# A change to a kernel

A Trainium2 kernel in raw Bass. Each change is traced through the code before it is run; then its result is given, and at the end why.

## The inputs

The reference program's inputs, by name, type and shape:

~~~text
L0_attn_x: float32 [4, 1024, 128]
L0_attn_w_kv_down: float32 [128, 128]
L0_attn_w_kv_up: float32 [128, 2048]
L0_attn_w_q: float32 [128, 1024]
L0_attn_w_out: float32 [1024, 128]
L0_ffn_w_gate: float32 [352, 128]
L0_ffn_w_up: float32 [352, 128]
L0_ffn_w_down: float32 [128, 352]
L1_attn_wq: float32 [128, 128]
L1_attn_bq: float32 [128]
L1_attn_wk: float32 [128, 128]
L1_attn_bk: float32 [128]
L1_attn_wv: float32 [128, 128]
L1_attn_bv: float32 [128]
L1_attn_wo: float32 [128, 128]
L1_attn_bo: float32 [128]
L1_attn_rel_bias: float32 [32, 16]
L1_ffn_W1: float32 [512, 128]
L1_ffn_b1: float32 [512]
L1_ffn_W2: float32 [128, 512]
L1_ffn_b2: float32 [128]
~~~

## The kernel

This version passes the check below. Parts that the changes do not touch are left out, as marked.

~~~python
from contextlib import ExitStack
import concourse.bass as bass
from concourse import mybir
F32 = mybir.dt.float32
F32R = mybir.dt.float32r
BF16 = mybir.dt.bfloat16
I32 = mybir.dt.int32
ALU = mybir.AluOpType
ACT = mybir.ActivationFunctionType
AX = mybir.AxisListType
ds = bass.ds
P = 128
RING = 3
SLOT = 1024
BANK = 512
FP4_BLOCK = 16
NEG = -1e30
def two_layers(nc, x, w_kv_down, w_kv_up, w_q, w_out, w_gate, w_up, w_down,
               wq1, bq1, wk1, bk1, wv1, bv1, wo1, bo1, rel_bias, W1, b1, W2, b2, onehot, out):
    B, T, C = x.shape
    TILES = B * T // P
    TPB = T // P
    HD = w_q.shape[1]
    PAIRS = HD // P
    HS = 64
    I = w_gate.shape[0]
    IC = [(0, P), (P, P), (2 * P, I - 2 * P)]
    EPS = 1e-5
    with ExitStack() as ctx:
        def sb(name, shape, dt=F32, pool=ctx):
            return pool.enter_context(nc.sbuf_tensor(name, shape, dt))
        def psum(name, shape, dt=F32):
            return ctx.enter_context(nc.psum_tensor(name, shape, dt))
        def sem(name):
            return ctx.enter_context(nc.semaphore(name))
        slot = [psum(f"slot{s}", [P, SLOT]) for s in range(3)]
        tbank = [slot[2][:, 0:BANK], slot[2][:, BANK:SLOT]]
        yspace = psum("yspace", [P, SLOT])
        ybank = [yspace[:, 0:BANK], yspace[:, BANK:SLOT]]
# ... lines 40 to 46 stand in the diff
            s0 = lambda name, shape, dt=F32: sb(name, shape, dt, L0)
            latT = s0("latT", [P, TILES * P])
            xqT = s0("xqT", [C, TILES * P])
            wq_all = s0("wq_all", [C, HD])
            wkv_all = s0("wkv_all", [P, 2 * HD])
# ... lines 52 to 58 stand in the diff
                xn_tok = sa("xn_tok", [P, TILES, C])
                xq_tok = sa("xq_tok", [P, T])
                tmp_u = sa("tmp_u", [P, T])
                tmp_e = sa("tmp_e", [P, T])
                tmp_s = sa("tmp_s", [P, T])
                stat = sa("stat", [P, 6, TILES])
                blk = sa("blk", [P, 4, T // FP4_BLOCK])
                wkd = sa("wkd", [C, P])
                wgu_raw = sa("wgu_raw", [P, 6, C])
                wd_raw = sa("wd_raw", [P, I])
                x_in = [sem(f"x_in{b}") for b in range(B)]
                w_in = sem("w_in")
                wgu_clear = sem("wgu_clear")
                gu_in = sem("gu_in")
                pool_ready = sem("pool_ready")
                ln_step = sem("ln_step")
                sq_done = sem("sq_done")
# ... lines 76 to 80 left out
                banks = [slot[0][:, 0:BANK], slot[0][:, BANK:], slot[1][:, 0:BANK], slot[1][:, BANK:],
# ... lines 82 to 91 left out
                def fp4(dve, src, dst, nblk, done):
                    n = nblk * FP4_BLOCK
                    v = lambda a: a.rearrange("p (k j) -> p k j", j=FP4_BLOCK)
                    wide = lambda a: a.unsqueeze(2).broadcast_to([P, nblk, FP4_BLOCK])
                    amax, scale, rs, inv = (blk[:, r, 0:nblk] for r in range(4))
                    fp4_steps(dve, v(src), v(dst), v(tmp_u[:, 0:n]), tmp_e[:, 0:n], tmp_u[:, 0:n], tmp_s[:, 0:n],
                              v(tmp_s[:, 0:n]), amax, scale, rs, inv, wide, q_step, lambda k: done + k)
                    return done + FP4_OPS
                @blockA.sync
                def _(sp):
                    for b in range(B):
                        sp.dma_start(x_tok[:, b * TPB:(b + 1) * TPB, :], x_v[:, b * TPB:(b + 1) * TPB, :]).then_inc(x_in[b], 16)
                    sp.dma_start(wkd[:, :], w_kv_down).then_inc(w_in, 16)
                    sp.dma_start(wq_all[:, :], w_q).then_inc(w_in, 16)
                    sp.dma_start(wkv_all[:, :], w_kv_up).then_inc(w_in, 16)
                    sp.dma_start(wo_all[:, :, :], w_out.rearrange("(g r) n -> r g n", r=P)).then_inc(w_in, 16)
                    sp.wait_ge(w_in, 64)
                @blockA.gpsimd
# ... lines 110 to 124 stand in the diff
                    def quantise(b):
                        dve.wait_ge(ln_step, LN_FIRST + 2 * (b + 1))
                        if b:
                            dve.wait_ge(grp_full, 6 * b)
                        q[0] = fp4(dve, xn_tok[:, b * TPB:(b + 1) * TPB, :].rearrange("p t c -> p (t c)"), xq_tok[:, :], T // FP4_BLOCK, q[0])
                    layer_norm_vector(nc, dve, x_tok, xn_tok, sqbuf, stat, (B, TPB, C), ln_step, sq_done, std_done, x_in, quantise)
                    q = q[0]
                    dve.wait_ge(gu_in, 96)
                    q = fp4(dve, wgu_raw[:, :, :].rearrange("p k c -> p (k c)"), wgu_raw[:, :, :].rearrange("p k c -> p (k c)"), 6 * C // FP4_BLOCK, q)
                    q = fp4(dve, wd_raw[:, :], wd_raw[:, :], I // FP4_BLOCK, q)
                @blockA.scalar
                def _(act):
                    act.wait_ge(wgu_clear, 1)
                    for i, w in enumerate((w_gate, w_up)):
                        act.dma_start(wgu_raw[:, 3 * i:3 * i + 2, :], w[0:2 * P, :].rearrange("(k p) c -> p k c", p=P)).then_inc(gu_in, 16)
# ... lines 140 to 146 stand in the diff
                        act.wait_ge(grp_full, g + 1)
                        at = b * T + h * BANK
                        if kind == "down":
                            nc.scalar.activation(wdT[:, 0:2, :], bank[:, 0:2 * P].rearrange("p (k c) -> p k c", c=C), ACT.Copy)
                            nc.scalar.activation(wdT[0:IC[2][1], 2, :], bank[0:IC[2][1], 2 * P:3 * P], ACT.Copy).then_inc(grp_free, 1)
                        elif kind in ("gate", "up"):
                            o = 0 if kind == "gate" else I
                            nc.scalar.activation(wguT[:, o:o + I], bank[:, 0:I], ACT.Copy).then_inc(grp_free, 1)
                        else:
                            dst = {"xn": xnT, "lat": latT, "xq": xqT}[kind]
# ... lines 157 to 163 stand in the diff
                        if g >= 8:
                            pe.wait_ge(grp_free, g - 7)
                        if kind == "xn":
                            pe.wait_ge(ln_step, LN_FIRST + 2 * (b + 1))
                            for j in range(4):
                                last = nc.tensor.transpose(bank[:, j * P:(j + 1) * P], xn_tok[:, b * TPB + 4 * h + j, :], ident[:, :])
                        elif kind == "lat":
                            pe.wait_ge(grp_free, g - 1)
                            last = nc.tensor.matmul(bank, wkd[:, :], xnT[:, b * T + h * BANK:b * T + (h + 1) * BANK], start=True, stop=True)
                        elif kind == "xq":
                            pe.wait_ge(q_step, FP4_OPS * (b + 1))
                            for j in range(4):
                                t = 4 * h + j
                                last = nc.tensor.transpose(bank[:, j * P:(j + 1) * P], xq_tok[:, t * C:(t + 1) * C], ident[:, :])
                        elif kind in ("gate", "up"):
                            pe.wait_ge(q_step, FP4_OPS * (B + 1))
                            for j, (o, n) in enumerate(IC):
                                last = nc.tensor.transpose(bank[:, o:o + n], wgu_raw[0:n, (0 if kind == "gate" else 3) + j, :], ident[0:n, 0:n])
                        else:
                            pe.wait_ge(q_step, FP4_OPS * (B + 2))
                            for j, (o, n) in enumerate(IC):
                                last = nc.tensor.transpose(bank[0:n, j * P:(j + 1) * P], wd_raw[:, o:o + n], ident[:, :])
                        last.then_inc(grp_full, 1)
            Bx = ExitStack()
            with Bx:
                sB = lambda name, shape, dt=F32: sb(name, shape, dt, Bx)
                PT_BUFS = 3
# ... lines 191 to 199 stand in the diff
                r_sb = sB("r_sb", [P, T])
                y_sb = sB("y_sb", [P, T])
                negmax = sB("negmax", [P, TPB, 2])
                sums = sB("sums", [P, TPB, 2])
                rsum = sB("rsum", [P, TPB, 2])
                rwide = sB("rwide", [P, TPB * P])
                eg = sB("eg", [P, I])
                gu = sB("gu", [P, 2, I])
                hb = sB("hb", [P, I])
                hu = sB("hu", [P, I])
                he = sB("he", [P, I])
                ht = sB("ht", [P, I])
                hblk = sB("hblk", [P, 4, I // FP4_BLOCK])
                hqT = sB("hqT", [P, 3, P])
                full = [sem(f"slot_full{s}") for s in range(RING)]
                free = [sem(f"slot_free{s}") for s in range(RING)]
                pv_done = sem("pv_done")
                staged_in = sem("staged_in")
                staged_out = sem("staged_out")
                ys_full = sem("ys_full")
# ... lines 220 to 228 stand in the diff
                h_step = sem("h_step")
                recip_step = sem("recip_step")
                TQ, TK, TV, TGU = range(4)
                TS = 4
                NS = 2 * TPB
                NS1 = NS // 2
                t_items = [(c, kt) for c in (1, 0) for kt in range(4 * c + 4)]
                NT = len(t_items)
# ... lines 237 to 243 stand in the diff
                order = [("s", n) for n in range(NS1)]
                for m in range(NT):
                    order += [("s", n) for n in c0_tiles(m)] + [("t", m)] + ["r"] * (m == R_AFTER) + ["h"] * (m == HT_AFTER)
                order = [task for task in order if task not in [("s", n) for n in Y_TILES]]
                at = {task: TS + k for k, task in enumerate(order)}
                t_task = [at["t", m] for m in range(NT)]
                TR, THT, TDN = at["r"], at["h"], TS + len(order)
                TO = TDN + 1
                assert s_before(INVERT_AT) == NS - NS1 and max(Y_TILES) < NS1 + S_LEAD
                PER = (TO + 1) // RING
# ... lines 254 to 260 stand in the diff
                FREE0 = FULL0 = Y0 = YS0 = 1
                PV0 = PT_BUFS
                def freed(eng, it, n):
                    eng.wait_ge(free[n % RING], FREE0 + it * PER + n // RING + 1)
                def filled(eng, it, n):
                    eng.wait_ge(full[n % RING], FULL0 + it * PER + n // RING + 1)
                def score_space(n):
                    if n in Y_TILES:
                        return yspace, ys_full, ys_free
                    return slot[at["s", n] % RING], full[at["s", n] % RING], free[at["s", n] % RING]
                def score_filled(eng, it, n):
                    if n in Y_TILES:
                        eng.wait_ge(ys_full, it * len(Y_TILES) + Y_TILES.index(n) + 1)
                    else:
                        filled(eng, it, at["s", n])
                def score_freed(eng, it, n):
                    if n in Y_TILES:
                        eng.wait_ge(ys_free, YS0 + it * len(Y_TILES) + Y_TILES.index(n) + 1)
                    else:
                        freed(eng, it, at["s", n])
                def p_at(i, k, w=P):
                    o = P * i * (i + 1) // 2 + P * k
                    return slice(o, o + w)
# ... lines 284 to 287 left out
                def ffn_ops(dve, it):
# ... lines 289 to 293 left out
                    def s1():
                        freed(dve, it, TGU)
# ... lines 296 to 309 left out
                def copy_probT(eng, it, m, copy):
# ... lines 311 to 313 left out
                    filled(eng, it, n)
                    eng.wait_ge(pv_done, PV0 + it * NT + m - PT_BUFS + 1)
                    copy(probT[m % PT_BUFS][:, :, j0:BANK],
                         slot[n % RING][:, :].rearrange("p (a t) -> p a t", a=2)[:, :, j0:BANK]).then_inc(free[n % RING], 1)
                blockB = Bx.enter_context(nc.Block())
                @blockB.gpsimd
                def _(pool):
                    nc.gpsimd.tensor_scalar(wq_all[:, :], wq_all[:, :], HS ** -0.5, None, ALU.mult).then_inc(wq_scaled, 1)
                    pool.wait_ge(wq_scaled, 1)
                    def body(b, g, it):
                        pool.wait_ge(proj_done, it + 1)
# ... lines 325 to 333 left out
                def _(pe):
                    pe.nop().then_inc(proj_done, 1)
                    for s in range(RING):
                        pe.nop().then_inc(full[s], 1)
                    for _ in range(PV0):
                        pe.nop().then_inc(pv_done, 1)
                    def body(b, g, it):
                        def claim(n):
                            pe.wait_ge(free[n % RING], FREE0 + it * PER + n // RING)
                            return slot[n % RING]
                        pe.wait_ge(staged_in, it + 1)
                        ps = claim(TQ)
                        for h in range(2):
                            last = nc.tensor.matmul(ps[:, h * BANK:(h + 1) * BANK], wq_s[:, :], xnT[:, ds(b * T + h * BANK, BANK)], start=True, stop=True)
                        last.then_inc(full[TQ % RING], 1)
                        ps = claim(TK)
                        for h in range(2):
                            last = nc.tensor.matmul(ps[:, h * BANK:(h + 1) * BANK], wk_s[:, :], lat_s[:, h * BANK:(h + 1) * BANK], start=True, stop=True)
                        last.then_inc(full[TK % RING], 1)
                        ps = claim(TV)
                        for k in range(TPB):
                            last = nc.tensor.matmul(ps[:, k * P:(k + 1) * P], lat_s[:, k * P:(k + 1) * P], wv_s[:, :], start=True, stop=True)
                        last.then_inc(full[TV % RING], 1)
                        ps = claim(TGU)
# ... lines 358 to 384 stand in the diff
                            ps = claim(t_task[m])
                            for a in range(2):
                                for j in range(max(kt - 4 * c, 0), 4):
                                    last = nc.tensor.transpose(ps[:, a * BANK + j * P:a * BANK + (j + 1) * P], prob[a][:, p_at(4 * c + j, kt)], ident[:, :])
                            last.then_inc(full[t_task[m] % RING], 1)
                        def product(m):
                            c, kt = t_items[m]
                            j0 = max(kt - 4 * c, 0) * P
                            if m == 0:
                                score_freed(pe, it, Y_TILES[-1])
                            freed(pe, it, t_task[m])
                            for a in range(2):
                                last = nc.tensor.matmul(ybank[c][a * HS:(a + 1) * HS, j0:BANK], v_sb[:, kt, a * HS:(a + 1) * HS],
                                                        probT[m % PT_BUFS][:, a, j0:BANK], start=(kt == 0), stop=(kt == 4 * c + 3),
# ... lines 399 to 405 stand in the diff
                            turned(m)
                            if m == R_AFTER:
                                pe.wait_ge(recip_done, it + 1)
                                ps = claim(TR)
                                for j in range(TPB):
                                    last = nc.tensor.transpose(ps[:, j * P:(j + 1) * P], rwide[:, j * P:(j + 1) * P], ident[:, :])
                                last.then_inc(full[TR % RING], 1)
                            if m == HT_AFTER:
                                pe.wait_ge(h_step, it * H_OPS + H_OPS)
                                ps = claim(THT)
                                for j, (o, n) in enumerate(IC):
                                    last = nc.tensor.transpose(ps[0:n, j * P:(j + 1) * P], hb[:, o:o + n], ident[:, :])
                                last.then_inc(full[THT % RING], 1)
                            if m >= LAG:
                                product(m - LAG)
                        for m in range(NT - LAG, NT):
                            product(m)
                        freed(pe, it, THT)
                        ps = claim(TDN)
                        for j, (o, n) in enumerate(IC):
                            last = nc.tensor.matmul(ps[:, 0:C], hqT[0:n, j, :], wdT[0:n, j, :], start=(j == 0), stop=(j == 2))
                        last.then_inc(full[TDN % RING], 1)
                        pe.wait_ge(staged_out, it + 1)
                        ps = claim(TO)
                        for c in (1, 0):
                            pe.wait_ge(y_done, Y0 + 2 * it + 2 - c)
                            for t in range(4 * c, 4 * c + 4):
                                last = nc.tensor.matmul(ps[:, t * P:(t + 1) * P], y_sb[:, t * P:(t + 1) * P], wo_s[:, :], start=True, stop=True)
                        last.then_inc(full[TO % RING], 1)
                    turns(pe, body)
                @blockB.scalar
                def _(act):
                    for s in range(RING):
                        act.nop().then_inc(free[s], 1)
                    act.nop().then_inc(ys_free, 1)
# ... lines 441 to 456 stand in the diff
                        gu_ps = slot[TGU % RING][:, :].rearrange("p (k c) -> p k c", c=BANK)
                        nc.scalar.activation(eg[:, :], gu_ps[:, 0, 0:I], ACT.Exp, scale=-1.0)
                        frees(nc.scalar.activation(gu[:, :, :], gu_ps[:, :, 0:I], ACT.Copy), TGU)
                        def exponentials(n):
                            i, a = s_order[n]
                            act.wait_ge(neg_ready, it * NS + n + 1)
                            w = (i + 1) * P
                            ps, _, tile_free = score_space(n)
                            nc.scalar.activation(prob[a][:, p_at(i, 0, w)], ps[:, 0:w], ACT.Exp, bias=negmax[:, i, a:a + 1],
                                                 accum_out=sums[:, i, a:a + 1]).then_inc(tile_free, 1)
                        for n in range(NS1):
                            exponentials(n)
                        for m in range(NT):
                            for n in c0_tiles(m):
                                exponentials(n)
                            if m not in DVE_ITEMS:
                                copy_probT(act, it, m, lambda out, src: nc.scalar.activation(out, src, ACT.Copy))
                            if m == R_AFTER:
                                filled(act, it, TR)
                                frees(nc.scalar.activation(r_sb[:, :], slot[TR % RING][:, :], ACT.Copy), TR)
                            if m == HT_AFTER:
                                filled(act, it, THT)
                                ps = slot[THT % RING]
                                nc.scalar.activation(hqT[:, 0:2, :], ps[:, 0:2 * P].rearrange("p (k c) -> p k c", c=P), ACT.Copy)
                                frees(nc.scalar.activation(hqT[0:IC[2][1], 2, :], ps[0:IC[2][1], 2 * P:3 * P], ACT.Copy), THT)
                    turns(act, body)
                @blockB.vector
# ... lines 484 to 504 stand in the diff
                            score_filled(dve, it, n)
                            nc.vector.tensor_reduce(negmax[:, i, a:a + 1], score_space(n)[0][:, 0:(i + 1) * P], AX.X, ALU.max,
                                                    negate=True).then_inc(neg_ready, 1)
                        def invert():
                            score_freed(dve, it, NS - 1)
                            nc.vector.reciprocal(rsum[:, :, :], sums[:, :, :]).then_inc(recip_step, 1)
                            dve.wait_ge(recip_step, it + 1)
                            nc.vector.tensor_copy(rwide[:, :].rearrange("p (k d) -> p k d", d=HS),
                                                  rsum[:, :, :].rearrange("p i a -> p (i a)").unsqueeze(2).broadcast_to([P, NS, HS])
                                                  ).then_inc(recip_done, 1)
                        def normalise(c):
                            nc.vector.tensor_tensor(y_sb[:, c * BANK:(c + 1) * BANK], ybank[c][:, :], r_sb[:, c * BANK:(c + 1) * BANK], ALU.mult).then_inc(y_done, 1)
                        for n in range(NS1):
                            maxima(n)
                        for m in range(NT):
                            for n in c0_tiles(m):
# ... lines 521 to 527 left out
                            if m == HT_AFTER:
                                freed(dve, it, TR)
# ... lines 530 to 533 left out
                        filled(dve, it, TDN)
                        dve.wait_ge(free[TO % RING], FREE0 + it * PER)
                        xt = x_tok[:, ds(it, 1), :].rearrange("p a c -> p (a c)")
                        nc.vector.tensor_tensor(xt, slot[TDN % RING][:, 0:C], xt, ALU.add)\
                            .then_inc(free[TDN % RING], 1)
                        filled(dve, it, TO)
                        freed(dve, it, TDN)
                        xt = x_tok[:, ds(b * TPB, TPB), :]
                        nc.vector.tensor_tensor(xt, slot[TO % RING][:, :].rearrange("p (t c) -> p t c", c=C), xt, ALU.add)\
                            .then_inc(free[TO % RING], 1)
# ... lines 544 to 557 left out
        with L1:
            s1 = lambda name, shape, dt=F32: sb(name, shape, dt, L1)
# ... lines 560 to 567 left out
            with Cx:
                sc = lambda name, shape, dt=F32: sb(name, shape, dt, Cx)
# ... lines 570 to 629 left out
                banks = [slot[0][:, 0:BANK], slot[0][:, BANK:], slot[1][:, 0:BANK], slot[1][:, BANK:],
# ... lines 631 to 640 left out
                GI = {g: n for n, g in enumerate(groups)}
# ... lines 642 to 644 left out
                def _(sp):
                    for i, w in enumerate((wq1, wk1, wv1, wo1)):
# ... lines 647 to 666 left out
                    for b in range(B):
                        for m, (hi, lo) in enumerate(((q_hi, q_lo), (k_hi, k_lo))):
# ... lines 669 to 680 left out
                def _(pool):
# ... lines 682 to 687 left out
                    nc.gpsimd.affine_select(out=flip[:, :], in_=flip[:, :], compare_op=ALU.not_equal, fill=1.0,
                                            base=-(P - 1), pattern=[[1, P]], channel_multiplier=1).then_inc(c_pool, 1)
                    nc.gpsimd.affine_select(out=group_sum[:, :].rearrange("p (j r) -> p j r", r=32),
                                            in_=group_sum[:, :].rearrange("p (j r) -> p j r", r=32),
                                            compare_op=ALU.not_equal, fill=1.0, base=-HD1, pattern=[[-32, 4], [0, 32]],
                                            channel_multiplier=1).then_inc(c_pool, 1)
# ... lines 694 to 696 left out
                    for n, o in enumerate((32, 40)):
                        nc.gpsimd.affine_select(out=qrow, in_=qrow, compare_op=ALU.not_equal, fill=1.0, base=-o,
                                                pattern=[[-1, TPB], [0, P]], channel_multiplier=1).then_inc(rows_step2, 1)
                        pool.wait_ge(rows_step2, n + 1)
                    nc.gpsimd.affine_select(out=rows[:, T:2 * T], in_=rows[:, T:2 * T], compare_op=ALU.not_equal, fill=1.0, base=-SHIFT,
                                            pattern=[[0, T]], channel_multiplier=1).then_inc(rows_step, 1)
# ... lines 703 to 714 left out
                    nc.gpsimd.tensor_tensor(bg, bf, band[0][:, :, :], ALU.subtract).then_inc(band_step, 1)
# ... lines 716 to 718 left out
                    nc.gpsimd.tensor_tensor(bf, bg, band[1][:, :, :], ALU.subtract).then_inc(band_step, 1)
# ... lines 720 to 725 left out
                def _(dve):
# ... lines 727 to 729 left out
                    for i, w in enumerate(raws):
# ... lines 731 to 736 left out
                    for i, w in enumerate(raws):
# ... lines 738 to 742 left out
                        nc.vector.tensor_tensor(tc_[:, :], ta[:, :], tb[:, :], ALU.subtract).then_inc(t_step, 1)
                        dve.wait_ge(t_step, n + 3)
                        nc.vector.tensor_tensor(ta[:, :], tc_[:, :], w, ALU.subtract).then_inc(t_step, 1)
# ... lines 746 to 755 left out
                    nc.vector.tensor_scalar(vals[:, :, :], vals[:, :, :], dcol[:, 0:1], None, ALU.subtract).then_inc(bias_step, 1)
# ... lines 757 to 763 left out
                    nc.vector.tensor_tensor(dcol[:, 3:4], dcol[:, 1:2], dcol[:, 2:3], ALU.subtract).then_inc(bias_step, 1)
# ... lines 765 to 774 left out
                    for b in range(B):
                        for m in range(2):
                            for h in range(2):
# ... lines 778 to 784 left out
                                nc.vector.tensor_tensor(qk_out[m][1][:, h * BANK:(h + 1) * BANK], qf[h][:, :], hi.bitcast(F32), ALU.subtract).then_inc(split_step, 1)
# ... lines 786 to 792 left out
                    for _ in range(2):
# ... lines 794 to 800 left out
                def _(act):
                    def evac_group(kind, b, h):
# ... lines 803 to 812 left out
                        if kind == "w4":
                            dst, src = w4T[:, :, :], bank.rearrange("p (k c) -> p k c", c=P)
                        elif kind == "xn":
                            dst, src = xnT[:, b * T + h * BANK:b * T + (h + 1) * BANK], bank
                        elif kind == "w1":
                            dst, src = W1T[:, :], bank
                        else:
                            dst, src = W2T[:, :, :], bank.rearrange("p (k c) -> p k c", c=C)
                        nc.scalar.activation(dst, src, ACT.Copy).then_inc(c_free, 1)
# ... lines 822 to 829 left out
                    nc.scalar.activation(bqk[:, 0:1], bqk[:, 0:1], ACT.Copy, scale=HD1 ** -0.5).then_inc(bq_scaled, 1)
# ... lines 831 to 844 left out
                def _(pe):
# ... lines 846 to 856 left out
                    for g, (kind, b, h) in enumerate(groups):
# ... lines 858 to 860 left out
                        if kind == "w4":
                            for i in range(4):
                                last = nc.tensor.transpose(bank[:, i * P:(i + 1) * P], w4_raw[:, i, :], ident[:, :])
                        elif kind == "xn":
                            pe.wait_ge(ln1, 5 * B + 2 * (b + 1))
                            for j in range(4):
                                last = nc.tensor.transpose(bank[:, j * P:(j + 1) * P], xn_tok[:, b * TPB + 4 * h + j, :], ident[:, :])
                        elif kind == "w1":
# ... lines 869 to 873 left out
                            for i in range(FC):
                                last = nc.tensor.transpose(bank[:, i * P:(i + 1) * P], W1_raw[:, i, :], ident[:, :])
                        elif kind == "w2":
                            pe.wait_ge(t_step, 14)
                            for i in range(FC):
                                last = nc.tensor.transpose(bank[:, i * P:(i + 1) * P], W2_raw[:, i * P:(i + 1) * P], ident[:, :])
# ... lines 880 to 896 left out
                    def up(t):
                        for f in range(FC):
                            if not (isinstance(t, int) and t == 0):
                                pe.wait_ge(up_free, FC * (t - 1) + f + 1)
                            cols = slice(0, BANK) if isinstance(t, int) and t == 0 else ds(t * BANK, BANK)
# ... lines 902 to 918 left out
            with D:
                sd = lambda name, shape, dt=F32: sb(name, shape, dt, D)
# ... lines 921 to 924 left out
                with D1:
# ... lines 926 to 928 left out
                    def _(dve):
# ... lines 930 to 932 left out
                    def _(pool):
# ... lines 934 to 975 left out
                def ring_tasks(g, last):
                    tasks = []
                    for n in range(XT):
                        tasks.append(("x", n))
                        if n == OUT_AT and g:
                            tasks.append("out_before")
                        if not last:
                            tasks += [("m", u) for u in m_after(n)]
                            if n == NM_AT:
                                tasks.append("nm")
# ... lines 986 to 991 left out
                for last in (False, True):
                    at = 0
                    for g in range(QUADS):
                        tasks = ring_tasks(g, last and g == QUADS - 1)
                        place[last, g] = {task: at + k for k, task in enumerate(tasks)}
# ... lines 997 to 999 left out
                def ring_claim(eng, b, pos):
                    eng.wait_ge(free1[pos % RING], FREE1 + AHEAD + b * PER_ROW + pos // RING)
                    return slot[pos % RING]
# ... lines 1003 to 1023 left out
                def _(sp):
                    def load(b, g):
# ... lines 1026 to 1028 left out
                        for r, t in enumerate((q_hi, q_hi, q_lo, q_lo)):
                            sp.dma_start(qs[s][r * HD1:(r + 1) * HD1, :, :].bitcast(F32), rows_of(t)).then_inc(qk_in[s], 16)
                        for r, t in enumerate((k_hi, k_lo, k_hi, k_lo)):
# ... lines 1032 to 1054 left out
                def _(pool):
# ... lines 1056 to 1067 left out
                def _(pe):
                    for _ in range(2):
                        pe.nop().then_inc(av_done, 1)
                    def m_score(b, pos, loads, g, u):
# ... lines 1072 to 1075 left out
                        ps = ring_claim(pe, b, pos)
                        band_at = m_band(i)
                        for h in range(T // BANK):
                            meets = [t for t, _ in band_at if t // 4 == h]
                            last_ = nc.tensor.matmul(ps[:, h * BANK:(h + 1) * BANK], qs[s][0:SHIFT, j, i * P:(i + 1) * P], ks[s][0:SHIFT, j, h * BANK:(h + 1) * BANK],
                                                     start=True, stop=not meets)
                            if meets:
                                o, f = meets[0] * P, (meets[0] - i + 1) * P
                                w = len(meets) * P
                                last_ = nc.tensor.matmul(ps[:, o:o + w], flip[:, :], bandT[:, 4 * g + j, f:f + w], start=False, stop=True)
                        last_.then_inc(full1[pos % RING], 1)
                    def nm_transpose(b, pos, pos_last):
                        ring_freed(pe, b, pos_last)
                        ring_claim(pe, b, pos)
                        nc.tensor.transpose(slot[pos % RING][0:4 * TPB, 0:P], nm[:, :], ident[:, :]).then_inc(full1[pos % RING], 1)
# ... lines 1091 to 1093 left out
                    def one(z, b, g, last):
# ... lines 1095 to 1113 left out
                        def inverses(z, c):
                            pe.wait_ge(inv_ready, 2 * z + c + 1)
                            for t in range(4):
                                last_ = nc.tensor.transpose(misc[:, t * P:(t + 1) * P], inv_wide[:, t * P:(t + 1) * P], ident[:, :])
                            last_.then_inc(inv_full, 1)
                        def project(z, g, pos):
                            pe.wait_ge(y_norm, YN0 + 2 * z + 2)
                            ps = ring_claim(pe, b, pos)
                            for t in range(TPB):
                                last_ = nc.tensor.matmul(ps[:, t * P:(t + 1) * P], y_sb[:, t * P:(t + 1) * P], wo_pad[:, g, :], start=True, stop=True)
# ... lines 1124 to 1126 left out
                        for n in range(XT):
                            c, kt, hp = x_task(n)
                            ps = ring_claim(pe, b, at["x", n])
                            band_at = x_band(c, kt)
                            for jj in range(2):
                                j = 2 * hp + jj
                                half = ps[:, jj * BANK:(jj + 1) * BANK]
# ... lines 1134 to 1150 left out
                            if not last:
                                nb, ng = ahead(b, g, 1)
                                for k, u in enumerate(m_after(n)):
# ... lines 1154 to 1167 left out
                def _(act):
                    act.nop().then_inc(y_copied, 1)
                    def one(z, b, g, last):
                        at = place[last, g]
                        def copy_y(c):
                            act.wait_ge(av_done, AV0 + AV * z + TPB * (c + 1))
                            act.wait_ge(y_norm, YN0 + 2 * z + c - 1)
                            nc.scalar.activation(y_raw[c][:, :], ymain[:, :], ACT.Copy).then_inc(y_copied, 1)
                        for n in range(XT):
# ... lines 1177 to 1180 left out
                            nc.scalar.activation(pT[hp][m % 2][:, :, :], slot[at["x", n] % RING][:, :].rearrange("p (j t) -> p j t", t=BANK), ACT.Exp)\
# ... lines 1182 to 1187 left out
                def _(dve):
                    for s in range(RING):
                        dve.engine_nop().then_inc(free1[s], 1)
                    for _ in range(YN0):
# ... lines 1192 to 1194 left out
                    def m_max(b, pos, u):
                        ring_filled(dve, b, pos)
                        nc.vector.tensor_reduce(nm[:, u:u + 1], slot[pos % RING][:, :], AX.X, ALU.max, negate=True).then_inc(free1[pos % RING], 1)
                    def nm_out(z, b, pos):
# ... lines 1199 to 1201 left out
                        nc.vector.tensor_copy(nmT[:, :], slot[pos % RING][0:4 * TPB, 0:P]).then_inc(free1[pos % RING], 1)
# ... lines 1203 to 1205 left out
                    def one(z, b, g, last):
# ... lines 1207 to 1216 left out
                        def add_out(pos):
                            ring_filled(dve, b, pos)
                            xt = x_tok[:, ds(b * TPB, TPB), :]
                            nc.vector.tensor_tensor(xt, slot[pos % RING][:, :].rearrange("p (t c) -> p t c", c=C), xt, ALU.add).then_inc(free1[pos % RING], 1)
# ... lines 1221 to 1241 left out
def layer_norm_vector(nc, dve, x, xn, sqbuf, stat, dims, step, squared, rooted, arrived=None, after=None):
    B, TPB, C = dims
    rows = [slice(b * TPB, (b + 1) * TPB) for b in range(B)]
    wide = lambda a: a.unsqueeze(2).broadcast_to([P, TPB, C])
    n = 0
    for b, r in enumerate(rows):
# ... lines 1248 to 1253 left out
        nc.vector.tensor_tensor(xn[:, r, :], x[:, r, :], wide(stat[:, 1, r]), ALU.subtract).then_inc(step, 1)
        n += 3
    for b, r in enumerate(rows):
# ... lines 1257 to 1261 left out
    for b, r in enumerate(rows):
# ... lines 1263 to 1269 left out
def layer_norm_scalar(nc, act, xn, sqbuf, stat, eps_col, dims, step, squared, rooted):
    B, TPB, _ = dims
    rows = [slice(b * TPB, (b + 1) * TPB) for b in range(B)]
    for b, r in enumerate(rows):
        act.wait_ge(step, 3 * (b + 1))
        nc.scalar.activation(sqbuf(b), xn[:, r, :], ACT.Square).then_inc(squared, 1)
    for b, r in enumerate(rows):
# ... lines 1277 to 1280 left out
def fp4_steps(dve, src, dst, u3, e, u, t, t3, amax, scale, rs, inv, wide, step, at, into=None):
    nv = dve
    ops = [
# ... lines 1284 to 1291 left out
        lambda: nv.tensor_tensor(t, t, e, ALU.subtract),
        lambda: nv.tensor_tensor(dst, t3, wide(scale), ALU.mult),
    ]
    for k, op in enumerate(ops):
# ... lines 1296 to 1301 left out
        else:
            into.append(run)
# ... lines 1304 to 1313 left out
def kernel(**inputs):
# ... lines 1315 to 1320 left out
    for name in _INS:
        a = _np.ascontiguousarray(inputs[name])
        arrays[f"in_{name}_dram"] = a
        args.append(nc.dram_tensor(f"in_{name}_dram", a.shape, _mybir.dt.from_np(a.dtype), kind="ExternalInput").ap())
    arrays["bucket_onehot"] = bucket_onehot()
    args.append(nc.dram_tensor("bucket_onehot", arrays["bucket_onehot"].shape, _mybir.dt.float32, kind="ExternalInput").ap())
    shape = inputs["L0_attn_x"].shape
    args.append(nc.dram_tensor("out_0_dram", shape, _mybir.dt.float32, kind="ExternalOutput").ap())
# ... lines 1329 to 1331 left out
~~~

## The check

Each version is built for the chip and then run in the instruction-level simulator with its race detector on. The run must end, and the outputs must be finite and agree with the reference within bounds. A version can fail by a data race, a semaphore race, a deadlock, NaN or inf, wrong values, a read of memory that it has not written, or a refusal by the build. The simulator fills memory that was never written with NaN and refuses most reads of bytes that still belong to an earlier tile. The race detector takes semaphore waits and drains, with what follows from them, as order. Queue order serves between TensorE's matmuls and transposes, except in the row-tile case below; on another engine it does not order a compute instruction's write after an earlier compute instruction's read, whatever the distance. It also counts as data races, when nothing orders them, two engines on one PSUM bank and 32-partition quadrant, reads included; two matmuls from different row tiles of one tiling mode into one bank and quadrant; and two Pool instructions in which different Q7 cores both read or both write the same 16 partitions, the cores being counted from each operand's start partition. A wait on an engine's compute instruction covers its earlier compute instructions. Most reads of SBUF or PSUM bytes last written under another tensor's name are refused, padding included.

## Change 1, to the kernel above

~~~diff
--- before.py
+++ after.py
@@ -40,7 +40,7 @@
         x_tok = sb("x_tok", [P, TILES, C])
         xnT = sb("xnT", [C, TILES * P])
         ident = sb("ident", [P, P])
-        identb = sb("identb", [P, P], BF16)
+        identb = sb("identb", [P, 2, P], BF16)
         eps_col = sb("eps_col", [P, 1])
         L0 = ExitStack()
         with L0:
@@ -52,7 +52,7 @@
             wo_all = s0("wo_all", [P, PAIRS, C])
             wguT = s0("wguT", [C, 2 * I])
             wdT = s0("wdT", [P, 3, C])
-            causal = s0("causal", [P, P], BF16)
+            causal = s0("causal", [P, 2, P], BF16)
             A = ExitStack()
             with A:
                 sa = lambda name, shape, dt=F32: sb(name, shape, dt, A)
@@ -110,15 +110,20 @@
                 def _(pool):
                     nc.gpsimd.memset(wgu_raw[:, :, :], 0.0).then_inc(wgu_clear, 1)
                     nc.gpsimd.memset(ident[:, :], 0.0).then_inc(pool_ready, 1)
-                    nc.gpsimd.memset(causal[:, :], 0.0).then_inc(pool_ready, 1)
+                    nc.gpsimd.memset(causal[:, :, :], 0.0).then_inc(pool_ready, 1)
+                    nc.gpsimd.memset(identb[:, :, :], 0.0).then_inc(pool_ready, 1)
                     nc.gpsimd.memset(eps_col[:, :], EPS).then_inc(pool_ready, 1)
-                    pool.wait_ge(pool_ready, 3)
+                    pool.wait_ge(pool_ready, 4)
                     nc.gpsimd.affine_select(out=ident[:, :], in_=ident[:, :], compare_op=ALU.not_equal, fill=1.0,
                                             base=0, pattern=[[-1, P]], channel_multiplier=1).then_inc(pool_ready, 1)
-                    nc.gpsimd.affine_select(out=causal[:, :], in_=causal[:, :], compare_op=ALU.is_ge, fill=NEG,
-                                            base=0, pattern=[[-1, P]], channel_multiplier=1).then_inc(pool_ready, 1)
-                    pool.wait_ge(pool_ready, 5)
-                    nc.gpsimd.tensor_copy(identb[:, :], ident[:, :]).then_inc(pool_ready, 1)
+                    for a in range(2):
+                        fold = slice(a * HS, (a + 1) * HS)
+                        pool.wait_ge(pool_ready, 5 + 2 * a)
+                        nc.gpsimd.affine_select(out=causal[fold, :, :], in_=causal[fold, :, :], compare_op=ALU.is_ge, fill=NEG,
+                                                base=0, pattern=[[HS, 2], [-1, P]], channel_multiplier=1).then_inc(pool_ready, 1)
+                        pool.wait_ge(pool_ready, 6 + 2 * a)
+                        nc.gpsimd.affine_select(out=identb[fold, :, :], in_=identb[fold, :, :], compare_op=ALU.not_equal, fill=1.0,
+                                                base=0, pattern=[[HS, 2], [-1, P]], channel_multiplier=1).then_inc(pool_ready, 1)
                 @blockA.vector
                 def _(dve):
                     q = [0]
@@ -140,7 +145,7 @@
                         act.dma_start(wgu_raw[0:I - 2 * P, 3 * i + 2, :], w[2 * P:I, :]).then_inc(gu_in, 16)
                     act.dma_start(wd_raw[:, 0:I // 2], w_down[:, 0:I // 2]).then_inc(gu_in, 16)
                     act.dma_start(wd_raw[:, I // 2:I], w_down[:, I // 2:I]).then_inc(gu_in, 16)
-                    act.wait_ge(pool_ready, 5)
+                    act.wait_ge(pool_ready, 9)
                     layer_norm_scalar(nc, act, xn_tok, sqbuf, stat, eps_col, (B, TPB, C), ln_step, sq_done, std_done)
                     for g, (kind, b, h) in enumerate(groups):
                         bank = banks[g % 8]
@@ -157,7 +162,7 @@
                             nc.scalar.activation(dst[:, at:at + BANK], bank, ACT.Copy).then_inc(grp_free, 1)
                 @blockA.tensor
                 def _(pe):
-                    pe.wait_ge(pool_ready, 5)
+                    pe.wait_ge(pool_ready, 9)
                     pe.wait_ge(w_in, 64)
                     for g, (kind, b, h) in enumerate(groups):
                         bank = banks[g % 8]
@@ -191,9 +196,8 @@
                 wq_s, wk_s, wv_s, wo_s = (sB(n, [P, P]) for n in ("wq_s", "wk_s", "wv_s", "wo_s"))
                 lat_s = sB("lat_s", [P, T])
                 xq_s = sB("xq_s", [P, P])
-                q_st = [sB(f"q_st{a}", [P, T], F32R) for a in range(2)]
-                k_hi2 = [sB(f"k_hi2{a}", [P, T], F32R) for a in range(2)]
-                k_lo2 = [sB(f"k_lo2{a}", [P, T], F32R) for a in range(2)]
+                q_sb = sB("q_sb", [P, T])
+                k_sb = sB("k_sb", [P, T])
                 v_sb = sB("v_sb", [P, TPB, P])
                 prob = [sB(f"prob{a}", [P, P * TPB * (TPB + 1) // 2]) for a in range(2)]
                 probT = [sB(f"probT{m}", [P, 2, BANK]) for m in range(PT_BUFS)]
@@ -220,9 +224,6 @@
                 ys_free = sem("ys_free")
                 proj_done = sem("proj_done")
                 wq_scaled = sem("wq_scaled")
-                hi_done = sem("hi_done")
-                lo_done = sem("lo_done")
-                qk_split = sem("qk_split")
                 neg_ready = sem("neg_ready")
                 recip_done = sem("recip_done")
                 y_done = sem("y_done")
@@ -237,7 +238,7 @@
                 LAG = 2
                 R_AFTER, HT_AFTER = 4, 10
                 INVERT_AT = 1
-                S_LEAD, S_PER = 3, 5
+                S_LEAD, S_PER = 4, 4
                 s_before = lambda m: min(S_LEAD + S_PER * m, NS - NS1)
                 c0_tiles = lambda m: range(NS1 + (s_before(m - 1) if m else 0), NS1 + s_before(m))
                 Y_TILES = [0, 4, 8]
@@ -254,7 +255,7 @@
                 TURNS = B * PAIRS
                 assert TURNS == TILES and (TO + 1) % RING == 0
                 tiles_of = {1: [7, 6, 5, 4], 0: [3, 2, 1, 0]}
-                s_order = [(tiles_of[c][2 * k + r], a) for c in (1, 0) for k in range(2) for a in range(2) for r in range(2)]
+                s_order = [(i, a) for c in (1, 0) for i in tiles_of[c] for a in range(2)]
                 H_OPS = 4 + FP4_OPS
                 H_AT = [0, 0, 0, 2, 5, 5, 8, 11, 11, H_OPS, H_OPS, H_OPS, H_OPS]
                 DVE_ITEMS = (1, 3, 5, 7, 9, 11)
@@ -358,27 +359,34 @@
                         nc.tensor.matmul(ps[:, 0:I], xq_s[:, :], wguT[:, 0:I], start=True, stop=True)
                         nc.tensor.matmul(ps[:, BANK:BANK + I], xq_s[:, :], wguT[:, I:2 * I], start=True, stop=True).then_inc(full[TGU % RING], 1)
                         def scores(n):
-                            i, a = s_order[n]
+                            i, _ = s_order[n]
                             if i == TPB - 1:
-                                pe.wait_ge(qk_split, 2 * it + a + 1)
-                                pe.wait_ge(hi_done, 6 * it + (4 if a == 0 else 6))
                                 freed(pe, it, TQ)
-                            ps, tile_full, tile_free = score_space(n)
-                            if n in Y_TILES:
-                                pe.wait_ge(y_done, Y0 + 2 * it)
-                                pe.wait_ge(ys_free, YS0 + it * len(Y_TILES) + Y_TILES.index(n))
-                            else:
-                                claim(at["s", n])
+                                freed(pe, it, TK)
+                            spaces = []
+                            for t in (n, n + 1):
+                                ps, tile_full, tile_free = score_space(t)
+                                if t in Y_TILES:
+                                    pe.wait_ge(y_done, Y0 + 2 * it)
+                                    pe.wait_ge(ys_free, YS0 + it * len(Y_TILES) + Y_TILES.index(t))
+                                else:
+                                    claim(at["s", t])
+                                spaces.append((ps, tile_full))
                             w = (i + 1) * P
                             for o in range(0, w, BANK):
                                 m = min(BANK, w - o)
-                                q = q_st[a][:, i * P:(i + 1) * P]
-                                first = nc.tensor.matmul(ps[:, o:o + m], q, k_hi2[a][:, o:o + m], start=True, stop=False)
-                                if n == 0 and o == 0:
-                                    first.then_inc(proj_done, 1)
-                                nc.tensor.matmul(ps[:, o:o + m], q, k_lo2[a][:, o:o + m], start=False, stop=(o + m < w))
-                            nc.tensor.matmul(ps[:, i * P:w], identb[:, :], causal[:, :], start=False, stop=True).then_inc(tile_full, 1)
-                        for n in range(NS1):
+                                for a, (ps, _) in enumerate(spaces):
+                                    own = slice(a * HS, (a + 1) * HS)
+                                    first = nc.tensor.matmul(ps[:, o:o + m], q_sb[own, i * P:(i + 1) * P], k_sb[own, o:o + m], start=True, stop=(o + m < w))
+                                    if n == 0 and o == 0 and a == 0:
+                                        first.then_inc(proj_done, 1)
+                            for k in range(2):
+                                for a, (ps, tile_full) in enumerate(spaces):
+                                    own = slice(a * HS, (a + 1) * HS)
+                                    masked = nc.tensor.matmul(ps[:, i * P:w], identb[own, k, :], causal[own, k, :], start=False, stop=(k == 1))
+                                    if k == 1:
+                                        masked.then_inc(tile_full, 1)
+                        for n in range(0, NS1, 2):
                             scores(n)
                         def turned(m):
                             c, kt = t_items[m]
@@ -399,7 +407,7 @@
                                                         skip_group_check=True)
                             last.then_inc(pv_done, 1)
                         for m in range(NT):
-                            for n in c0_tiles(m):
+                            for n in c0_tiles(m)[::2]:
                                 scores(n)
                             if t_items[m][1] == 0:
                                 score_freed(pe, it, NS1 - 1 if m == 0 else NS - 1)
@@ -441,16 +449,8 @@
                     def body(b, g, it):
                         def frees(ins, n):
                             ins.then_inc(free[n % RING], 1)
-                        def high(dst, n, a):
-                            nc.scalar.activation(dst[a][a * HS:(a + 1) * HS, :], slot[n % RING][a * HS:(a + 1) * HS, :], ACT.Copy).then_inc(hi_done, 1)
                         filled(act, it, TQ)
-                        for a in range(2):
-                            high(q_st, TQ, a)
-                        filled(act, it, TK)
-                        for a in range(2):
-                            high(k_hi2, TK, a)
-                            act.wait_ge(hi_done, 6 * it + 3 + 2 * a)
-                            nc.scalar.activation(k_hi2[a][(1 - a) * HS:(2 - a) * HS, :], k_hi2[a][a * HS:(a + 1) * HS, :].bitcast(F32), ACT.Copy).then_inc(hi_done, 1)
+                        frees(nc.scalar.activation(q_sb[:, :], slot[TQ % RING][:, :], ACT.Copy), TQ)
                         filled(act, it, TV)
                         frees(nc.scalar.activation(v_sb[:, :, :], slot[TV % RING][:, :].rearrange("p (k c) -> p k c", c=P), ACT.Copy), TV)
                         filled(act, it, TGU)
@@ -484,21 +484,8 @@
                 def _(dve):
                     dve.engine_nop().then_inc(y_done, 1)
                     def body(b, g, it):
-                        own = lambda a: slice(a * HS, (a + 1) * HS)
-                        for a in range(2):
-                            dve.wait_ge(hi_done, 6 * it + a + 1)
-                            last = nc.vector.tensor_tensor(q_st[a][own(1 - a), :], slot[TQ % RING][own(a), :], q_st[a][own(a), :].bitcast(F32), ALU.subtract)
-                        last.then_inc(free[TQ % RING], 1)
-                        for a in range(2):
-                            dve.wait_ge(hi_done, 6 * it + 3 + 2 * a)
-                            last = nc.vector.tensor_tensor(k_lo2[a][own(a), :], slot[TK % RING][own(a), :], k_hi2[a][own(a), :].bitcast(F32), ALU.subtract)
-                            if a == 0:
-                                last.then_inc(lo_done, 1)
-                                dve.wait_ge(lo_done, it + 1)
-                            else:
-                                last.then_inc(free[TK % RING], 1)
-                                freed(dve, it, TK)
-                            nc.vector.tensor_copy(k_lo2[a][own(1 - a), :], k_lo2[a][own(a), :].bitcast(F32)).then_inc(qk_split, 1)
+                        filled(dve, it, TK)
+                        nc.vector.tensor_copy(k_sb[:, :], slot[TK % RING][:, :]).then_inc(free[TK % RING], 1)
                         h_ops = ffn_ops(dve, it)
                         def maxima(n):
                             i, a = s_order[n]
~~~

### Trace

**Step 1: the hunks.**
- `identb` and `causal` become `[P, 2, P]` BF16.
- Pool setup: a memset of `identb` is added, `causal` and `identb` are filled per 64-partition fold, and the `pool_ready` values change.
- ACT and PE wait for `pool_ready` 9 instead of 5.
- `q_st`, `k_hi2`, `k_lo2` go; `q_sb`, `k_sb` `[P, T]` F32 come.
- Semaphores `hi_done`, `lo_done`, `qk_split` go.
- `S_LEAD, S_PER` go from 3, 5 to 4, 4.
- `s_order` becomes i outer, a inner.
- `scores(n)` does two heads at once, K=64 each, into two spaces; the mask is two K=64 matmuls per head. The loops step by 2.
- ACT copies TQ to `q_sb` and frees TQ; DVE copies TK to `k_sb` and frees TK.

**Step 2: Pool counts.** The memsets of `ident`, `causal`, `identb` and `eps_col` give 4, matching `wait_ge(pool_ready, 4)`. `ident` select gives 5. With a=0: wait 5, `causal` gives 6, wait 6, `identb` gives 7. With a=1: wait 7, gives 8, wait 8, gives 9. ACT and PE wait for 9, the full total.

Do fold 1's Pool cores clash? Its operands start at partition 64, so cores 0-3 serve 64-127, where the memset used cores 4-7. Every fold-1 select has a wait covering all earlier Pool instructions (7, then 8). The next printed Pool instruction is in `blockB`, another Block; the exact barrier is not printed, yet cross-block buffers of the kernel such as `wq_all` rest on it.

**Step 3: mask contents.** The pattern `[[HS, 2], [-1, P]]` gives l + 64k - c, with l counted from the slice's start. `identb` is 1 where r = l + 64k. `causal` is NEG where l + 64k < c. Summing over l in 0..63 and k in 0, 1 gives mask[r, c] once for every r in 0..127, for each head. Is l counted from partition 64 in fold 1? The Trainium skill does not say; the check counts Pool cores from the operand's start, which fits l = 0 there, and an absolute count would need another base. Zero times -1e30 stays zero, so nothing non-finite arises. Both folds are written by memset under their own names before the selects.

**Step 4: ring constants.** TPB=8, NS=16, NS1=8, NT=12. `s_before(0)`=4 and `s_before(1)`=8, so `c0_tiles(0)` is 8..11, `c0_tiles(1)` is 12..15, and the rest are empty. Both starts are even, so `[::2]` gives 8, 10, 12, 14. The assertion wants `s_before(1)` = 8 and 8 < 12: both hold. Order length is 13 + 12 + 2 = 27, so TDN=31, TO=32, 33 divides by 3, PER=11.

Positions: s1=4, s2=5, s3=6, s5=7, s6=8, s7=9, s9=10, s10=11, s11=12, t0=13, s12..s15=14..17, t1=18.

**Step 5: can claiming two spaces before filling either deadlock?** Pair (0,1): yspace and position 4, which needs TK freed by DVE. Pair (2,3): positions 5 and 6 need TV and TGU freed, both by ACT before its exponentials. Pair (4,5): `ys_free` for tile 0 and position 4 freed. Pair (6,7): positions 5, 6. Pair (8,9): `ys_free` of tile 4 and position 7. Pair (10,11): positions 8, 9. t0 needs position 10. Pair (12,13): positions 11, 12. Pair (14,15): positions 13 and 14. Position 13 is t0, copied by ACT at m=0, whose `pv_done` demand is 1 and already met. Position 14 is s12, filled by the previous pair; DVE does `maxima(12)` at m=1 before `invert`, and ACT then does `exponentials(12)`. No claim waits for a member of its own pair. `invert` waits for tile 15's exponential, which needs only maxima already issued. The chain moves.

**Step 6: q_sb and k_sb.** Who writes before PE reads? At n=0, i=7, PE does `freed(pe, it, TQ)` and `freed(pe, it, TK)`; these increments are attached to the two copies themselves, so the data is there. Only n=0 meets i=7 now, and later pairs follow it on PE.

Can the next turn overwrite them early? ACT does `filled(act, it, TQ)` and DVE `filled(dve, it, TK)`, on matmuls issued after all previous scores. A wait on a PE matmul covers its earlier ones.

The removed `lo_done` and `qk_split` waits guarded only removed buffers; the `hi_done` waits also ordered DVE's reads of the TQ and TK slots, which `filled(dve, it, TK)` now does for TK. `proj_done` still rides on the first score matmul of the turn, after all projections.

**Step 7: free counts.** TQ used to be freed by DVE, now once by ACT; TK once by DVE. Each slot's next fill waits for the previous release, so increments are serial. The start nop on `free[1]` precedes DVE's increment, since `claim(TK)` needs it.

**Step 8: row tiles.** Slices 0:64 and 64:128 give row tiles at 0 and 64. The PSUM page of the Trainium skill says two row tiles may not write one bank and quadrant together. Here head 0 writes only `spaces[0]`, head 1 only `spaces[1]`, mask included. Pair (0,1) is yspace and slot 1; (2,3) slots 2 and 0; (6,7) slots 2 and 0; (10,11) slots 2 and 0; (12,13) slots 2 and 0; (14,15) slots 1 and 2. Never shared.

Between tasks slot 2 goes from s12 (row tile 0) to s15 (row tile 1): the claim waits for s12's exponential, itself after its full. In yspace only tiles 0, 4, 8 land, all head 0, chained by `ys_free`; products enter after `score_freed(pe, it, 8)`, and the next turn waits on `y_done`.

**Step 9: accumulation.** For w=1024, chunk 0 has start and stop; chunk 1 starts and leaves stop to the k=1 mask at 896:1024. For w=640 the second chunk is 512:640 with its mask on the same columns. Start clears a bank's bits, and each bank has one group. The k=1 mask adds onto k=0. `full` comes at k=1, after all writes of that head. Operands share start partitions, and no output crosses a bank.

**Step 10: order of tiles.** `sums` and `negmax` are indexed by (i, a), shared through `s_order`. Transposes for c=1 wait for tile 7's exponential, and for c=0 for tile 15's; the groups are the same sets as before. Full FP32 products replace the hi/lo split, dropping no needed term.

**Step 11: space and unseen uses.** Block B loses 24 KiB and gains 8; block A grows by 512 bytes. `identb` lives in the outer context; layer-1 lines that might use it are left out and give no printed evidence.

**Step 12: weighing.** No step leaves a fault. The riskiest new access is the concurrent row-tile writes, closed by `for a, (ps, _) in enumerate(spaces)` with a claim for each space. The residual doubts are the channel origin in fold 1 and unseen `identb` uses. The version is expected to pass.

Verdict before the run: it passes the check (chance of passing: 84 in 100).

### Result

The version passed the check. It also gave the right result on a Trainium2 chip.

## Why change 1 passed

A near version failed with a data race:

~~~text
RaceCondition: Serialization hazard (Pool instruction with Q7 core 4 reading SBUF partitions 64-79 then Pool instruction with Q7 core 0 reading SBUF partitions 64-79): the earlier instruction is Pool instruction #11 and engine Pool is only synchronized with Pool instructions through #9 when the current instruction issues; two Q7 cores both reading, or both writing, the same 16 SBUF partitions at the same time can corrupt data and hang the Pool engine (seen on trn2 hardware). Make the Pool engine wait for the earlier instruction's completion before it issues the current one.
Earlier instruction:
[cut]
~~~

From that version to this one:

~~~diff
--- before.py
+++ after.py
@@ -119,6 +119,8 @@
                     for a in range(2):
                         fold = slice(a * HS, (a + 1) * HS)
+                        pool.wait_ge(pool_ready, 5 + 2 * a)
                         nc.gpsimd.affine_select(out=causal[fold, :, :], in_=causal[fold, :, :], compare_op=ALU.is_ge, fill=NEG,
                                                 base=0, pattern=[[HS, 2], [-1, P]], channel_multiplier=1).then_inc(pool_ready, 1)
+                        pool.wait_ge(pool_ready, 6 + 2 * a)
                         nc.gpsimd.affine_select(out=identb[fold, :, :], in_=identb[fold, :, :], compare_op=ALU.not_equal, fill=1.0,
                                                 base=0, pattern=[[HS, 2], [-1, P]], channel_multiplier=1).then_inc(pool_ready, 1)
~~~

The easiest place to break was the Pool set-up loop. The rule comes from the settled core numbering and the message. Cores count from the operand's start partition, and two cores may not both read, or both write, the same 16 partitions unordered.

The `ident` select starts at partition 0, so core 4 reads 64-79. `causal[fold, :, :]` with a=1 starts at 64, so core 0 reads 64-79.

The near version lacks both waits in the loop, leaving only `pool.wait_ge(pool_ready, 4)` before all five selects. Its message names core 4 reading, then core 0 reading, partitions 64-79. The pair is likely the `ident` select and the first fold-1 select, because the message's instruction text is cut.

Here `pool.wait_ge(pool_ready, 5 + 2 * a)` asks for 7 at a=1, which covers `ident` (5), `causal` fold 0 (6) and `identb` fold 0 (7).

The other new risk is K=64 matmuls from two row tiles. Each head writes only its own entry of `spaces`. Slot 2 passes from tile 12 (head 0) to tile 15 (head 1) only after `claim(at["s", t])` has waited for tile 12's exponential.

The trace in hindsight. The forecast was right. Step 2 decided the Pool part: it counted cores from the operand's start and found waits 7 and 8. Its example pair was the memset, which the wait for 4 already closes. The read pair that the near version most likely met is the `ident` select against fold 1, covered by the same wait for 7. Step 8 decided the row-tile part, and its slots recount correctly. 

Step 3 rested on a guess that the select counts channels from the slice's start; the right values settle it. Steps 2 and 11 leaned on the unprinted block boundary and unseen `identb` uses; the pass and the chip's right result leave no fault there.

To carry over. When a full-height Pool instruction is followed by one whose operand starts at partition 64, count the cores of each from its own start. Check for a wait between them that covers every earlier full-height instruction, even where the tensors differ.
